# A change to a kernel

A Trainium2 kernel in raw Bass. Each change is traced through the code before it is run; then its result is given, and at the end why.

## The inputs

The reference program's inputs, by name, type and shape:

~~~text
x: float32 [16, 128, 1024]
ctx_4096: float32 [16, 128, 1024]
g_xattn: float32 [2]
g_ffn: float32 [2]
L0_xattn_Wq: float32 [128, 128]
L0_xattn_bq: float32 [128]
L0_xattn_Wk: float32 [128, 128]
L0_xattn_bk: float32 [128]
L0_xattn_Wv: float32 [128, 128]
L0_xattn_bv: float32 [128]
L0_xattn_Wo: float32 [128, 128]
L0_xattn_bo: float32 [128]
L0_ffn_gamma: float32 [1024]
L0_ffn_beta: float32 [1024]
L0_ffn_w1: float32 [1024, 1024]
L0_ffn_b1: float32 [1024]
L0_ffn_w3: float32 [1024, 1024]
L0_ffn_b3: float32 [1024]
L1_xattn_Wq: float32 [1024, 1024]
L1_xattn_bq: float32 [1024]
L1_xattn_Wk: float32 [1024, 1024]
L1_xattn_bk: float32 [1024]
L1_xattn_Wv: float32 [1024, 1024]
L1_xattn_bv: float32 [1024]
L1_xattn_interference: float32 [16, 4, 4]
L1_xattn_amp: float32 [1]
L1_xattn_Wo: float32 [1024, 1024]
L1_xattn_bo: float32 [1024]
L1_ffn_gate_w: float32 [2752, 1024]
L1_ffn_up_w: float32 [2752, 1024]
L1_ffn_down_w: float32 [1024, 2752]
L1_ffn_gate_a: float32 [16, 1024]
L1_ffn_gate_b: float32 [2752, 16]
L1_ffn_up_a: float32 [16, 1024]
L1_ffn_up_b: float32 [2752, 16]
L1_ffn_down_a: float32 [16, 2752]
L1_ffn_down_b: float32 [1024, 16]
~~~

## The kernel

This version passes the check below. Parts that the changes do not touch are left out, as marked.

~~~python
from contextlib import ExitStack
import concourse.bass as bass
from concourse import mybir
F32 = mybir.dt.float32
F32R = mybir.dt.float32r
BF16 = mybir.dt.bfloat16
I32 = mybir.dt.int32
ALU = mybir.AluOpType
ACT = mybir.ActivationFunctionType
AX = mybir.AxisListType
P = 128
B = 16
D = 1024
NK = D // P
EPS = 1e-5
class Scope:
    def __init__(self, nc, ctx, tag):
        self.nc, self.ctx, self.tag = nc, ctx, tag
        ctx.enter_context(nc.cleanup_on_exit())
    def sb(self, name, shape, dt=F32):
        return self.ctx.enter_context(self.nc.sbuf_tensor(f"{self.tag}_{name}", shape, dt))
    def ps(self, name, shape, dt=F32):
        return self.ctx.enter_context(self.nc.psum_tensor(f"{self.tag}_{name}", shape, dt))
    def sem(self, name):
        return self.nc.alloc_semaphore(name=f"{self.tag}_{name}")
# ... lines 26 to 29 left out
def wait_apart(eng, settled, *waits):
    waits = [(sem, value if isinstance(value, int) else eng.to_reg(value)) for sem, value in waits]
    eng.wait_ge(settled, 1)
    for sem, value in waits:
        eng.wait_ge(sem, value)
def window_attention(nc, x_in, ctx_in, gates, wq, wk, wv, wo, bq, bk, bv, bo, x_out):
    H, W = 8, 16
    HD = P // H
    G, NG = 32, P // 32
# ... lines 39 to 43 left out
    XS = 5
    with ExitStack() as ctx:
        s = Scope(nc, ctx, "w")
        x = s.sb("x", [P, XS, D])
        cond = s.sb("cond", [P, 2, D])
        xn = s.sb("xn", [P, D])
# ... lines 50 to 60 left out
        bias = s.sb("bias", [P, 4])
# ... lines 62 to 64 left out
        ident = s.sb("ident", [P, P])
# ... lines 66 to 71 left out
        st = s.sb("st", [P, 2, 6])
        mv = s.sb("mv", [P, 2])
        half = s.sb("half", [P, 1])
        rstd = s.sb("rstd", [P, 1])
# ... lines 76 to 80 left out
        tps = s.ps("tps", [P, D])
# ... lines 82 to 85 left out
        S = {n: s.sem(n) for n in names}
        xl = [s.sem(f"xl{i}") for i in range(XS)]
        cl = [s.sem(f"cl{i}") for i in range(2)]
        vld = [s.sem(f"vld{i}") for i in range(2)]
        block = ctx.enter_context(nc.Block())
# ... lines 91 to 99 left out
            def load_x(n):
                past(sp, "res", n - XS + 1)
                sp.dma_start(x[:, n % XS, :], x_in[n]).then_inc(xl[n % XS], 16)
# ... lines 103 to 187 left out
                pool.tensor_tensor(rstd[:, :], mv[:, 1:2], half[:, :], ALU.pow).then_inc(S["rstd"], 1)
# ... lines 189 to 241 left out
                dve.tensor_scalar(mv[:, 1:2], mv[:, 1:2], EPS, None, ALU.add).then_inc(S["aggr"], 1)
# ... lines 243 to 245 left out
                dve.tensor_scalar(xn[:, :], x[:, n % XS, :], mv[:, 0:1], rstd[:, 0:1], ALU.subtract, ALU.mult).then_inc(S["xn"], 1)
# ... lines 247 to 290 left out
                dve.tensor_reduce(sm[:, :], scu, AX.X, ALU.add).then_inc(S["sum"], 1)
                dve.wait_ge(S["sum"], n + 1)
                dve.reciprocal(rs[:, :], sm[:, :]).then_inc(S["rcp"], 1)
            def normalize(b):
                dve.wait_ge(S["pvo"], b + 1)
                dve.wait_ge(S["rcp"], b + 1)
                past(dve, "ot", b)
                dve.tensor_tensor(on[:, :].rearrange("p (i c) -> p i c", c=HD), pvp[:, :].rearrange("p (i c) -> p i c", c=HD),
                                  rs[:, :].unsqueeze(2).to_broadcast([P, NK * H, HD]), ALU.mult).then_inc(S["on"], 1)
            def result(b):
                dve.wait_ge(S["wo"], b + 1)
                past(dve, "out", 16 * b)
                dve.scalar_tensor_tensor(out=y[:, :], in0=pvp[:, :], scalar=bias[:, 3:4],
                                         in1=x[:, b % XS, :], op0=ALU.add, op1=ALU.add).then_inc(S["res"], 1)
# ... lines 305 to 330 left out
        def _(pe):
# ... lines 332 to 360 left out
            def turn(b):
                pe.wait_ge(S["ex"], b + 1)
                past(pe, "oe", b)
                for t in range(NK):
                    m = pe.transpose(tps[:, P * t:P * t + P], sc[:, t, :, :].rearrange("p h c -> p (h c)"), ident[:, :])
                m.then_inc(S["pt"], 1)
# ... lines 367 to 415 left out
def layer_norm_steps(nc, dve, S, n, src, st, mv, rstd_ready, tag=""):
    for c in range(2):
        dve.bn_stats(st[:, c, :], src[:, 512 * c:512 * c + 512]).then_inc(S["stats" + tag], 1)
    wait_apart(dve, S["c1"], (S["stats" + tag], 2 * n + 2))
    dve.bn_aggr(mv[:, :], st[:, :, :]).then_inc(S["aggr" + tag], 1)
    dve.wait_ge(S["aggr" + tag], 2 * n + 1)
    dve.tensor_scalar(mv[:, 1:2], mv[:, 1:2], EPS, None, ALU.add).then_inc(S["aggr" + tag], 1)
    dve.wait_ge(rstd_ready, n + 1)
def quantized_ffn_queries(nc, x_in, gates, gamma, beta, w1, b1, w3, b3, x_out, wq_in, bq, mixing, amp, q_out):
    QMAX = 127.0
    MAGIC = 1.5 * 2 ** 23
    M = mixing.shape[2]
    NW = 2 * NK
    with ExitStack() as ctx:
# ... lines 430 to 432 left out
        rows = s.sb("rows", [P, 4, D])
        qwh = s.sb("qwh", [P, NK, NK, P], F32R)
        qwl = s.sb("qwl", [P, NK, NK, P], F32R)
        xt = [s.sb(f"xt{i}", [P, 2, NK, 2 * P], F32R) for i in range(2)]
# ... lines 437 to 442 left out
        xn = s.sb("xn", [P, D])
# ... lines 444 to 448 left out
        ident = s.sb("ident", [P, P])
# ... lines 450 to 453 left out
        mt = s.sb("mt", [P, NK, M])
        am = s.sb("am", [P, 2])
        braw = s.sb("braw", [P, NK])
        bmix = s.sb("bmix", [P, NK])
        g = s.sb("g", [P, 2])
        wm = s.sb("wm", [P, 2, 3])
        st = s.sb("st", [P, 2, 6])
        mv = s.sb("mv", [P, 2])
        sty = s.sb("sty", [P, 2, 6])
        mvy = s.sb("mvy", [P, 2])
        half = s.sb("half", [P, 1])
        magic = s.sb("magic", [P, 1])
        rstd = s.sb("rstd", [P, 2])
        sx = s.sb("sx", [P, 2, 2])
        sv = s.sb("sv", [P, 2])
        raw = [h, u, r, v]
        mix = y[:, :].rearrange("p (k g m) -> p k g m", k=NK, m=M)
# ... lines 471 to 474 left out
        tps = s.ps("tps", [P, 4, P])
        gps = s.ps("gps", [P, 2, 512])
# ... lines 477 to 481 left out
        S = {n: s.sem(n) for n in names}
        qo = [s.sem(f"qo{i}") for i in range(2)]
        wld = [s.sem(f"wld{i}") for i in range(4)]
        qld = [s.sem(f"qld{i}") for i in range(4)]
        block = ctx.enter_context(nc.Block())
        def queries_at(b):
# ... lines 488 to 491 left out
            first = 0 if b % 2 else NK // 2
            return [((b - 3) // 2, n) for n in range(first, first + NK // 2)]
        @block.sync
        def _(sp):
# ... lines 496 to 499 left out
            def load_x(n):
                sp.wait_ge(S["xl"], 16 * n)
                sp.dma_start(x[:, n % 4, :], x_in[n]).then_inc(S["xl"], 16)
# ... lines 503 to 548 left out
        def _(pool):
            pool.memset(half[:, :], -0.5)
            pool.memset(magic[:, :], MAGIC).then_inc(S["magic"], 1)
            pool.memset(ones[:, :], 1.0)
            pool.memset(gm[:, :, :], 1.0)
            pool.memset(ident[:, :], 0.0).then_inc(S["c1"], 1)
            pool.wait_ge(S["c1"], 1)
            pool.affine_select(out=ident[:, :], in_=ident[:, :], compare_op=ALU.not_equal, fill=1.0, base=0,
                               pattern=[[-1, P]], channel_multiplier=1)
            pool.affine_select(out=gm[:, :, :], in_=gm[:, :, :], compare_op=ALU.is_ge, fill=0.0, base=0,
                               pattern=[[-M, P // M], [0, M]], channel_multiplier=1).then_inc(S["c1"], 1)
            pool.wait_ge(S["c1"], 2)
            pool.affine_select(out=gm[:, :, :], in_=gm[:, :, :], compare_op=ALU.is_ge, fill=0.0, base=M - 1,
                               pattern=[[M, P // M], [0, M]], channel_multiplier=-1)
            pool.tensor_copy(identb[:, :], ident[:, :]).then_inc(S["c1"], 1)
            def power(n):
                pool.wait_ge(S["aggr"], 2 * n + 2)
                pool.tensor_tensor(rstd[:, 0:1], mv[:, 1:2], half[:, :], ALU.pow).then_inc(S["rstd"], 1)
            def power_y(n):
                pool.wait_ge(S["aggry"], 2 * n + 2)
                pool.tensor_tensor(rstd[:, 1:2], mvy[:, 1:2], half[:, :], ALU.pow).then_inc(S["rstdy"], 1)
            power(0)
            power(1)
            for b in range(B):
                if b:
                    power_y(b - 1)
                if b + 2 < B:
                    power(b + 2)
            power_y(B - 1)
        @block.scalar
        def _(act):
# ... lines 580 to 583 left out
            def weights(n):
                i, ob = n // NK, n % NK
                act.wait_ge(S["wt"], n + 1)
                act.copy(wt[:, i, :, P * ob:P * ob + P], tb[:, :, :]).then_inc(S["wte"], 1)
                act.wait_ge(S["dg"], n + 1)
                if i:
                    act.activation(swb[:, 1, P * ob:P * ob + P], sbc[:, n % 2, :], ACT.Copy, scale=g[:, 1:2]).then_inc(S["swb"], 1)
                else:
                    act.copy(swb[:, 0, P * ob:P * ob + P], sbc[:, n % 2, :]).then_inc(S["swb"], 1)
# ... lines 593 to 632 left out
            def high(n, a):
                act.wait_ge(S["tt"], 2 * n + a + 1)
                if n >= 4:
                    act.wait_ge(S["g"], NK * (n // 2 - 1))
                act.copy(xt[n // 2 % 2][:, 0, 4 * a:4 * a + 4, P * (n % 2):P * (n % 2) + P], tps[:, :, :]).then_inc(S["th"], 1)
# ... lines 638 to 671 left out
        def _(dve):
# ... lines 673 to 694 left out
                dve.tensor_scalar(am[:, 1:2], am[:, 0:1], 0.1, None, ALU.mult).then_inc(S["am"], 1)
                dve.wait_ge(S["am"], 1)
                dve.tensor_scalar(mt[:, :, :], mt[:, :, :], am[:, 1:2], None, ALU.mult).then_inc(S["mt"], 1)
# ... lines 698 to 702 left out
                dve.tensor_tensor(mixf, mixf, ident[:, :].unsqueeze(1).to_broadcast([P, NK, P]), ALU.add).then_inc(S["mix"], 1)
# ... lines 704 to 725 left out
            def norm(n):
                dve.wait_ge(S["xr"], n)
                dve.scalar_tensor_tensor(out=h[:, :], in0=x[:, n % 4, :], scalar=mv[:, 0:1], in1=rows[:, 0, :],
                                         op0=ALU.subtract, op1=ALU.mult).then_inc(S["y2"], 1)
                dve.wait_ge(S["y2"], n + 1)
                dve.wait_ge(S["rstd"], n + 1)
                dve.scalar_tensor_tensor(out=h[:, :], in0=h[:, :], scalar=rstd[:, 0:1], in1=rows[:, 1, :],
                                         op0=ALU.mult, op1=ALU.add).then_inc(S["y3"], 1)
            def with_bias(n):
                dve.wait_ge(S["y2"], n + 1)
                dve.tensor_tensor(x[:, n % 4, :], x[:, n % 4, :], rows[:, 3, :], ALU.add).then_inc(S["xb"], 1)
            def scales(to, inv, n, done):
                dve.wait_ge(S[done + "m"], n)
                dve.tensor_scalar(to, to, 1.0 / QMAX, 1e-8, ALU.mult, ALU.max).then_inc(S[done], 1)
# ... lines 740 to 745 left out
            def quant_x(n):
                dve.wait_ge(S["xr"], n + 1)
                dve.wait_ge(S["tx"], n)
                dve.tensor_scalar(xq[:, :], u[:, :], MAGIC, QMAX, ALU.subtract, ALU.min).then_inc(S["xq"], 1)
            def scale_h(n):
                dve.wait_ge(S["mm1"], n + 1)
                dve.wait_ge(S["vr"], n)
                dve.scalar_tensor_tensor(out=v[:, :], in0=ps1[:, :], scalar=sx[:, n % 2, 0:1], in1=swb[:, 0, :],
                                         op0=ALU.mult, op1=ALU.mult).then_inc(S["hs"], 1)
                dve.wait_ge(S["hs"], n + 1)
                dve.tensor_tensor(v[:, :], v[:, :], rows[:, 2, :], ALU.add).then_inc(S["hb"], 1)
# ... lines 757 to 761 left out
            def quant_v(n):
                dve.wait_ge(S["vr"], n + 1)
                dve.wait_ge(S["tv"], n)
                dve.tensor_scalar(vq[:, :], r[:, :], MAGIC, QMAX, ALU.subtract, ALU.min).then_inc(S["vq"], 1)
            def result(n):
                dve.wait_ge(S["mm2"], n + 1)
                dve.wait_ge(S["out"], 16 * n)
                dve.scalar_tensor_tensor(out=y[:, :], in0=ps2[:, :], scalar=sv[:, 0:1], in1=swb[:, 1, :],
                                         op0=ALU.mult, op1=ALU.mult).then_inc(S["t2"], 1)
                dve.wait_ge(S["t2"], n + 1)
                dve.wait_ge(S["xb"], n + 1)
                dve.tensor_tensor(y[:, :], y[:, :], x[:, n % 4, :], ALU.add).then_inc(S["res"], 1)
# ... lines 774 to 776 left out
            def norm_y(n):
                dve.wait_ge(S["rstdy"], n + 1)
                dve.wait_ge(S["tt"], 2 * n)
                dve.tensor_scalar(xn[:, :], y[:, :], mvy[:, 0:1], rstd[:, 1:2], ALU.subtract, ALU.mult).then_inc(S["xn"], 1)
            def low(n, a):
                to = xt[n // 2 % 2][:, :, 4 * a:4 * a + 4, P * (n % 2):P * (n % 2) + P]
                dve.wait_ge(S["th"], 2 * n + a + 1)
                dve.tensor_tensor(to[:, 1, :, :], tps[:, :, :], to[:, 0, :, :], ALU.subtract).then_inc(S["tl"], 1)
# ... lines 785 to 796 left out
            for b in range(B):
                if b + 1 < B:
                    scale_x(b + 1)
                if b:
                    result(b - 1)
# ... lines 802 to 804 left out
                    stats_y(b - 1)
                scale_v(b)
                if b:
                    norm_y(b - 1)
                if b + 2 < B:
                    stats_x(b + 2)
# ... lines 811 to 824 stand in the diff
            low(B - 1, 0)
            low(B - 1, 1)
        @block.tensor
        def _(pe):
            pe.wait_ge(S["c1"], 3)
            def turn(of):
                for k in range(NK):
                    m = pe.transpose(tb[:, k, :], of[:, P * k:P * k + P], identb[:, :])
                return m
            def weights(n):
                pe.wait_ge(S["wq"], n + 1)
                pe.wait_ge(S["wte"], n)
                turn(xq).then_inc(S["wt"], 1)
                pe.wait_ge(S["dge"], n + 1)
                pe.wait_ge(S["swb"], n)
                pe.matmul(sbc[:, n % 2, :], ones[:, :], diag[:, n % 2, :], start=True, stop=True).then_inc(S["dg"], 1)
            def query_weights(n):
# ... lines 842 to 845 left out
                m.then_inc(S["wp"], 1)
            for n in range(NW):
                weights(n)
                if n == 0:
                    pe.wait_ge(S["mix"], 1)
                    for k in range(NK):
                        m = pe.matmul(gps[:, 0, k:k + 1], mixf[:, k, :], braw[:, k:k + 1], start=True, stop=True)
                    m.then_inc(S["bp"], 1)
                if n % 2:
                    query_weights(n // 2)
            def product(out, lhs, i, sem):
# ... lines 857 to 860 left out
                m.then_inc(S[sem], 1)
            def turn_x(n):
# ... lines 863 to 865 left out
                turn(xq).then_inc(S["tx"], 1)
# ... lines 867 to 870 left out
            def turn_v(n):
                pe.wait_ge(S["vq"], n + 1)
                pe.wait_ge(S["txe"], min(n + 2, B))
                turn(vq).then_inc(S["tv"], 1)
# ... lines 875 to 878 left out
            def turn_y(n, a):
                pe.wait_ge(S["xn"], n + 1)
# ... lines 881 to 884 left out
            def queries(c, n):
                pe.wait_ge(S["tl"], 4 * c + 4)
                if c == 0 and n == 0:
                    pe.wait_ge(S["bm"], 1)
                pe.wait_ge(S["ge"], max(NK * c + n - 1, 0))
# ... lines 890 to 915 left out
                turn_v(b)
                for c, n in Q[3:]:
                    queries(c, n)
                second_product(b)
            for a in range(2):
                turn_y(B - 1, a)
# ... lines 922 to 928 stand in the diff
    with ExitStack() as ctx:
        s = Scope(nc, ctx, tag)
        xh = s.sb("xh", [P, NK, TOK], F32R)
        xl = s.sb("xl", [P, NK, TOK], F32R)
        wraw = [s.sb(f"wraw{i}", [P, D]) for i in range(2)]
# ... lines 934 to 940 stand in the diff
        gm = s.sb("gm", [P, P // M, M])
        ident = s.sb("ident", [P, P])
# ... lines 943 to 958 stand in the diff
        def _(sp):
# ... lines 960 to 976 stand in the diff
                wait_apart(sp, S["c1"], (S["ge"], NC * n + NC), (S["out"], 16 * n))
                sp.dma_start(out.rearrange("b p n t -> n p b t")[n],
                             y[:, i, :].rearrange("p (b t) -> p b t", t=P)).then_inc(S["out"], 16)
            with sp.Fori(0, NB // 2 - 1) as j:
                for i in range(2):
                    wait_apart(sp, S["c1"], (S["wld"], 32 * j + 16 * i + 32), (S["wp"], 2 * j + i + 1))
                    load_w(2 * j + 2 + i, i)
                    store(2 * j + i, i)
            store(NB - 2, 0)
            store(NB - 1, 1)
# ... lines 987 to 994 stand in the diff
            pool.affine_select(out=ident[:, :], in_=ident[:, :], compare_op=ALU.not_equal, fill=1.0, base=0,
                               pattern=[[-1, P]], channel_multiplier=1)
            pool.affine_select(out=gm[:, :, :], in_=gm[:, :, :], compare_op=ALU.is_ge, fill=0.0, base=0,
                               pattern=[[-M, P // M], [0, M]], channel_multiplier=1).then_inc(S["c1"], 1)
# ... lines 999 to 1035 stand in the diff
            dve.wait_ge(S["c1"], 3)
            dve.tensor_scalar(am[:, 1:2], am[:, 0:1], 0.1, None, ALU.mult).then_inc(S["am"], 1)
            dve.wait_ge(S["am"], 1)
            dve.tensor_scalar(mt[:, :, :], mt[:, :, :], am[:, 1:2], None, ALU.mult).then_inc(S["mt"], 1)
            dve.wait_ge(S["mt"], 1)
            for k in range(NK):
                dve.tensor_tensor(mix[:, k, :, :], gm[:, :, :], mt[:, k, :].unsqueeze(1).to_broadcast([P, P // M, M]),
                                  ALU.mult).then_inc(S["mg"], 1)
# ... lines 1044 to 1098 stand in the diff
                for k in range(NK):
                    m = pe.matmul(wps[:, k, :], wraw[i][:, P * k:P * k + P],
# ... lines 1101 to 1122 stand in the diff
                    weights(2 * j + 2 + i, i)
                    products(2 * j + 1 + i, 1 - i)
            products(NB - 1, 1)
def lane_attention(nc, q_in, kv_in, x_in, gates, wot, bo, x_out):
    U = 8
    HD = P // U
    M = 4
    VW = 32
    SCALE = HD ** -0.5
    TURN, ATTEND, BACK = 2, 3, 4
    EVENTS = list("SSSSSSOSWSV")
    RING = len(EVENTS)
    with ExitStack() as ctx:
        s = Scope(nc, ctx, "a")
# ... lines 1137 to 1139 left out
        kv = [s.sb(f"kv{i}", [P, 2 * NK, P]) for i in range(2)]
# ... lines 1141 to 1154 left out
        ident = s.sb("ident", [P, P])
# ... lines 1156 to 1159 left out
        tps = s.ps("tps", [P, U, P])
# ... lines 1161 to 1165 left out
        S = {n: s.sem(n) for n in names}
        block = ctx.enter_context(nc.Block())
        def schedule(first, last):
# ... lines 1169 to 1178 left out
            for k, (ev, c, _) in enumerate(own):
                at = k + len(before) - 2
# ... lines 1181 to 1194 left out
        LAST = RING - 1
# ... lines 1196 to 1204 left out
        def _(sp):
            sp.dma_start(g[:, 0:1], everywhere(gates[1:2], P)).then_inc(S["consts"], 16)
# ... lines 1207 to 1242 left out
        def _(pool):
# ... lines 1244 to 1274 left out
        def _(act):
# ... lines 1276 to 1289 left out
            def body(b, par, first, last):
                for ev, c, k, holder in schedule(first, last):
                    if ev == "S":
                        if not (first and c < TURN):
                            i, _, cc = lagging(b, c, TURN)
                            evac_t(i, cc)
                        if not (first and c < ATTEND):
                            i, _, cc = lagging(b, c, ATTEND)
# ... lines 1298 to 1315 left out
        def _(dve):
# ... lines 1317 to 1328 left out
            def normalize(i, b, c, par):
                dve.wait_ge(S["ot"], i + 1)
                o = ops[:, 0:2 * P].rearrange("p (u w) -> p u w", w=VW)
                dve.reciprocal(rs[:, c % 2, :], o[:, :, HD:HD + 1].rearrange("p u a -> p (u a)")).then_inc(S["rcp"], 1)
                dve.wait_ge(S["rcp"], i + 1)
                if c == 0 and (not isinstance(b, int) or b):
                    dve.wait_ge(S["oh"], b - 1)
                dve.tensor_tensor(on[par][:, P * c:P * c + P].rearrange("p (h d m) -> p h m d", h=2, m=M),
                                  o[:, :, 0:HD].rearrange("p (h m) d -> p h m d", m=M),
                                  rs[:, c % 2, :].rearrange("p (h m) -> p h m", m=M).unsqueeze(3).to_broadcast([P, 2, M, HD]),
                                  ALU.mult).then_inc(S["on"], 1)
# ... lines 1340 to 1342 left out
            def result(n, sl):
                dve.wait_ge(S["w"], n + 1)
                dve.wait_ge(S["xb"], n + 1)
                dve.wait_ge(S["out"], 16 * n)
                dve.tensor_tensor(y[:, :], rflat[:, sl, :], xb[:, :], ALU.add).then_inc(S["res"], 1)
# ... lines 1348 to 1379 left out
        def _(pe):
# ... lines 1381 to 1386 left out
            def scores(b, par, c, sl):
# ... lines 1388 to 1390 left out
                for a in range(2):
                    rows = slice(64 * a, 64 * a + 64)
# ... lines 1393 to 1395 left out
            def turn(i, c):
                pe.wait_ge(S["ex"], i + 1)
                pe.wait_ge(S["te"], i)
                for u in range(U):
                    m = pe.transpose(tps[:, u, :], e[:, c % 4, u, :], ident[:, :])
                m.then_inc(S["t"], 1)
# ... lines 1402 to 1431 left out
            def body(b, par, first, last):
                for ev, c, k, holder in schedule(first, last):
# ... lines 1434 to 1436 left out
                    if ev == "S":
                        scores(b, par, c, sl)
                        if not (first and c < TURN):
                            i, _, cc = lagging(b, c, TURN)
                            turn(i, cc)
                        if not (first and c < ATTEND):
                            i, bb, cc = lagging(b, c, ATTEND)
                            attend(i, par if c >= ATTEND else 1 - par, cc, bb)
                        if not (first and c < BACK):
                            i, _, cc = lagging(b, c, BACK)
# ... lines 1447 to 1455 left out
            n = NK * (B - 1)
            for k in range(NK, NK + BACK):
                if k - TURN < NK:
                    turn(n + k - TURN, k - TURN)
                if k - ATTEND < NK:
                    attend(n + k - ATTEND, 1, k - ATTEND, B - 1)
# ... lines 1462 to 1498 stand in the diff
    LAST = NF - 1
    REST = HID - LAST * P
    NC = TOK // 512
    NT = TOK // P
    TC = 512 // P
    R3 = gate_a.shape[0]
# ... lines 1505 to 1507 left out
    SLOT = 2 * D
    with ExitStack() as ctx:
        s = Scope(nc, ctx, "g")
        base = -(-nc.sbuf_base // 32) * 32
        ctx.enter_context(nc.sbuf_tensor("g_arena", [P, LAST * SLOT + D], F32R))
        def at(name, slot, shape):
            return nc.alloc_sbuf_tensor_at(f"g_{name}", shape, F32R, offset=base + int(4 * SLOT * slot))
        xs = [at(f"xs{c}", 4 * c, [P, 2, NK, 512]) for c in range(NC)]
        wt = [[at(f"wt{m}{i}", 16 + 2 * i + m, [P, 2, D]) for i in range(2)] for m in range(2)]
        la = at("la", 20, [P, D])
        lb = at("lb", 20.5, [P, D])
        sl = [at(f"sl{i}", 21 + i * 0.1875, [P, 3, P]) for i in range(2)]
        wd = [at(f"wd{f}", f, [P, 2, D]) for f in range(LAST)]
        wdl = at("wdl", LAST, [P, D])
        h0 = at("h0", 16, [P, RING, 2, 256])
        raw = [s.sb(f"raw{m}", [P, D]) for m in range(3)]
# ... lines 1524 to 1526 left out
        ident = s.sb("ident", [P, P])
        g = s.sb("g", [P, 2])
        st = s.sb("st", [P, 2, 6])
        mv = s.sb("mv", [P, 2])
        half = s.sb("half", [P, 1])
        rstd = s.sb("rstd", [P, 1])
        sg, hf = act_out[:, 0, :], act_out[:, 1, :]
        res = [xb[0][:, :], xb[1][:, :], raw[0][:, :], act_out[:, :, :].rearrange("p a n -> p (a n)")]
        ps = s.ps("ps", [P, 8, 512])
        gps = ps[:, 0:4, :].rearrange("p (b m) n -> p b m n", m=2)
        wps = ps[:, 4:6, :].rearrange("p a n -> p (a n)")
        tps = ps[:, 6:8, :].rearrange("p a n -> p (a n)")
# ... lines 1539 to 1543 left out
        S = {n: s.sem(n) for n in names}
        xld = [s.sem(f"xld{i}") for i in range(2)]
        wld = [s.sem(f"wld{m}") for m in range(3)]
        dld = [s.sem(f"dld{i}") for i in range(2)]
        hst = [s.sem(f"hst{i}") for i in range(2)]
        hld = [s.sem(f"hld{i}") for i in range(RING)]
        rld = [s.sem(f"rld{t}") for t in range(TC)]
        out_s = [s.sem(f"out{t}") for t in range(TC)]
        block = ctx.enter_context(nc.Block())
# ... lines 1553 to 1556 left out
        def parts(f, m):
# ... lines 1558 to 1560 left out
        def stored(n):
# ... lines 1562 to 1571 left out
        def _(sp):
            def load_x(n):
                if n >= 2:
                    sp.wait_ge(S["xt"], n - 1)
                sp.dma_start(xb[n % 2][:, :], x_in[n]).then_inc(xld[n % 2], 16)
            def load_factors(f, i):
                if not isinstance(f, int) or f >= 2:
                    wait_apart(sp, S["c1"], (S["sld"], 48 * f), (S["wp"], merged(f - 2, 2) + 1))
# ... lines 1580 to 1715 left out
        def _(pool):
# ... lines 1717 to 1727 left out
                pool.tensor_tensor(rstd[:, :], mv[:, 1:2], half[:, :], ALU.pow).then_inc(S["rstd"], 1)
            def low(f, i, m):
                pool.wait_ge(S["wh"], parts(f, m) + 1)
                pool.tensor_tensor(wt[m][i][:, 1, :], raw[m][:, :], wt[m][i][:, 0, :], ALU.subtract).then_inc(S["wl"], 1)
# ... lines 1732 to 1756 left out
        def _(act):
# ... lines 1758 to 1761 left out
            def high(f, i, m):
                act.wait_ge(S["wa"], merged(f, m) + 1)
                if not isinstance(f, int) or f >= 2:
                    act.wait_ge(S["gu"], NC * (f - 1))
                act.copy(wt[m][i][:, 0, :], raw[m][:, :]).then_inc(S["wh"], 1)
# ... lines 1767 to 1778 left out
            def gated(f, i, c):
# ... lines 1780 to 1782 left out
                if is_last(f):
                    src, rows = gps[0:P - REST, c % 2, 0, :], slice(P - REST, P)
                else:
                    src, rows = gps[:, c % 2, 0, :], slice(0, P)
# ... lines 1787 to 1815 left out
        def _(dve):
            def normalize(n):
                dve.wait_ge(xld[n % 2], 16 * (n // 2) + 16)
                layer_norm_steps(nc, dve, S, n, xb[n % 2], st, mv, S["rstd"])
                dve.tensor_scalar(xb[n % 2][:, :], xb[n % 2][:, :], mv[:, 0:1], rstd[:, 0:1],
                                  ALU.subtract, ALU.mult).then_inc(S["xn"], 1)
# ... lines 1822 to 1838 left out
            def gated(f, i, c):
# ... lines 1840 to 1842 left out
                if is_last(f):
                    src, rows = gps[P - REST:P, c % 2, 0, :], slice(P - REST, P)
                else:
                    src, rows = gps[:, c % 2, 1, :], slice(0, P)
# ... lines 1847 to 1881 left out
            def result(q, t):
                n = TC * q + t
                dve.wait_ge(S["pd"], NP * q + NP - 1 + t // 2)
                dve.wait_ge(rld[t], 16 * q + 16)
                dve.tensor_tensor(res[t], ps[:, BANK[t]:BANK[t] + 2, :].rearrange("p a n -> p (a n)"), res[t],
                                  ALU.add).then_inc(S["res"], 1)
# ... lines 1888 to 1891 left out
        def _(pe):
            pe.wait_ge(S["c1"], 2)
            def turn(n):
                pe.wait_ge(S["xn"], n + 1)
                if n:
                    pe.wait_ge(S["xtl"], n)
                for k in range(NK):
                    m = pe.transpose(tps[:, P * k:P * k + P], xb[n % 2][:, P * k:P * k + P], ident[:, :])
                m.then_inc(S["xt"], 1)
            def merge(f, i, m):
# ... lines 1902 to 1912 left out
                w.then_inc(S["wp"], 1)
# ... lines 1914 to 1923 left out
            pe.wait_ge(S["consts"], 16 * 4)
# ... lines 1925 to 1930 left out
            def step(f, i):
                first = isinstance(f, int) and f == 0
                for c in range(NC):
                    n = NC * f + c
                    if first:
                        pe.wait_ge(S["xtl"], TC * c + TC)
                    if c == 0:
                        pe.wait_ge(S["wl"], parts(f, 0) + 1 if is_last(f) else parts(f, 1) + 1)
# ... lines 1939 to 1947 left out
            def down_piece(q, p, tile):
# ... lines 1949 to 1952 left out
                for t in (0, 1) if p % 2 == 0 else (2, 3):
                    if f == 0:
# ... lines 1955 to 1958 left out
                        elif t == 1:
                            pe.wait_ge(S["xtl"], NT)
                        else:
                            pe.wait_ge(S["hf"], NC * NF + t - 3)
                    cols = slice(P * (t % 2), P * (t % 2) + P)
                    for o in range(2):
                        os = slice(512 * o, 512 * o + 512)
                        to = ps[:, BANK[t] + o, :]
# ... lines 1967 to 1969 left out
                        else:
                            for a, (l, r) in enumerate(((0, 0), (0, 1), (1, 0))):
# ... lines 1972 to 1976 left out
            with pe.Fori(1, NC) as q:
                for p in range(NP):
                    down_piece(q, p, h)
def gated_decoder(nc, a, out):
    def scratch(name, shape):
        return nc.dram_tensor(name, shape, F32, kind="Internal").ap()
    x1, x2, x3 = (scratch(f"x{i}", (B, P, D)) for i in (1, 2, 3))
    x, cond = a["x"], a["ctx_4096"]
    w = {n: a[f"L0_xattn_{n}"] for n in ("Wq", "Wk", "Wv", "Wo", "bq", "bk", "bv", "bo")}
    window_attention(nc, x, cond, a["g_xattn"], w["Wq"], w["Wk"], w["Wv"], w["Wo"],
                     w["bq"], w["bk"], w["bv"], w["bo"], x1)
    f = {n: a[f"L0_ffn_{n}"] for n in ("gamma", "beta", "w1", "b1", "w3", "b3")}
    q = scratch("q", (B, P, NK, P))
    kv = scratch("kv", (B, P, 2 * NK, P))
# ... lines 1991 to 2003 stand in the diff
def kernel(**inputs):
    import numpy as _np
    import concourse.bacc as _bacc
    from concourse import mybir as _mybir
    from concourse.bass_utils import run_bass_kernel_spmd as _run
    v = {name: _np.asarray(value) for name, value in inputs.items()}
    for name in ["L0_xattn_W" + n for n in "qkvo"] + ["L1_xattn_Wo"] + ["L1_ffn_" + n for n in
                 ("gate_w", "up_w", "down_w", "gate_b", "up_b", "down_b")]:
        v[name] = v[name].T
    v["L1_xattn_Wkv"] = _np.concatenate([v.pop("L1_xattn_Wk"), v.pop("L1_xattn_Wv")])
    v["L1_xattn_bkv"] = _np.concatenate([v.pop("L1_xattn_bk"), v.pop("L1_xattn_bv")]).reshape(-1, 128).T
    v["L1_xattn_bq"] = v["L1_xattn_bq"].reshape(-1, 128).T
    heads, lanes, _ = v["L1_xattn_interference"].shape
    channels = v["L1_xattn_Wq"].shape[0] // (heads * lanes)
    per = 128 // (channels * lanes)
    mixing = v["L1_xattn_interference"].reshape(heads // per, per, 1, lanes, lanes).transpose(1, 2, 3, 0, 4)
    v["L1_xattn_interference"] = _np.broadcast_to(mixing, (per, channels, lanes, heads // per, lanes)).reshape(
# ... lines 2021 to 2023 left out
    for name, value in v.items():
        value = _np.ascontiguousarray(value)
        arrays[f"in_{name}_dram"] = value
        args[name] = nc.dram_tensor(f"in_{name}_dram", value.shape, _mybir.dt.from_np(value.dtype), kind="ExternalInput").ap()
    out = nc.dram_tensor("out_0_dram", v["x"].shape, _mybir.dt.from_np(v["x"].dtype), kind="ExternalOutput").ap()
    gated_decoder(nc, args, out)
    r = _run(nc, [arrays], core_ids=[0])
    return r.results[0]["out_0_dram"]
~~~

## The check

Each version is built for the chip and then run in the instruction-level simulator with its race detector on. The run must end, and the outputs must be finite and agree with the reference within bounds. A version can fail by a data race, a semaphore race, a deadlock, NaN or inf, wrong values, a read of memory that it has not written, or a refusal by the build. The simulator fills memory that was never written with NaN and refuses most reads of bytes that still belong to an earlier tile.

## Change 1, to the kernel above

~~~diff
--- before.py
+++ after.py
@@ -811,14 +811,14 @@
                 quant_v(b)
                 if b + 2 < B:
                     norm(b + 2)
+                if b:
+                    low(b - 1, 0)
                 if b + 1 < B:
                     scale_h(b + 1)
                 if b:
-                    low(b - 1, 0)
+                    low(b - 1, 1)
                 if b + 2 < B:
                     with_bias(b + 2)
-                if b:
-                    low(b - 1, 1)
             result(B - 1)
             stats_y(B - 1)
             norm_y(B - 1)
@@ -922,7 +922,12 @@
             for n in range(NK):
                 queries(B // 2 - 1, n)
 TOK = B * P
-def projections(nc, tag, x_in, norm_x, w, bias, mixing, amp, out):
+def projections(nc, tag, x_in, w, bias, mixing, amp, out, left, right, out_left, out_right):
+    jobs = [(a, o, (0, 1, 0)) for a, o in zip(left, out_left)] + [(a, o, (0, 0, 1)) for a, o in zip(right, out_right)]
+    widths = [a.shape[0] * a.shape[1] // P for a, _, _ in jobs]
+    starts = [sum(widths[:n]) for n in range(len(jobs))]
+    def flat(rows):
+        return rows.rearrange("r n -> (r n)").rearrange("(p c) -> p c", p=P)
     NB = w.shape[0] // P
     M = mixing.shape[2]
     NC = TOK // 512
@@ -934,7 +939,6 @@
         wh = [s.sb(f"wh{i}", [P, NK, P], F32R) for i in range(2)]
         wl = [s.sb(f"wl{i}", [P, NK, P], F32R) for i in range(2)]
         x = s.sb("x", [P, 2, D])
-        xn = s.sb("xn", [P, 2, D]) if norm_x else None
         y = s.sb("y", [P, 2, TOK])
         mt = s.sb("mt", [P, NK, M])
         mix = s.sb("mix", [P, NK, P // M, M])
@@ -943,16 +947,17 @@
         am = s.sb("am", [P, 2])
         braw = s.sb("braw", [P, NB])
         bmix = s.sb("bmix", [P, NB])
-        st = s.sb("st", [P, 2, 6])
-        mv = s.sb("mv", [P, 2])
-        half = s.sb("half", [P, 1]) if norm_x else None
-        rstd = s.sb("rstd", [P, 1])
+        factors = s.sb("factors", [P, sum(widths)])
+        parts = s.sb("parts", [P, 2, sum(widths)], F32R)
         wps = s.ps("wps", [P, NK, P])
         gps = s.ps("gps", [P, NC, 512])
-        bps = s.ps("bps", [P, NB])
-        tps = gps[:, :, :].rearrange("p (s c) n -> p s (c n)", s=2)
+        tps2 = s.ps("tps", [P, D])
+        bps = gps[:, 0, 0:NB]
+        def turned(n):
+            return tps2[:, :] if n % 2 or n >= 12 else gps[:, 2:4, :].rearrange("p c n -> p (c n)")
         xld = [s.sem(f"xld{i}") for i in range(2)]
-        names = ("consts c1 am mt mg mix stats aggr rstd xn xt xth xtl wld wp wh wl bp bm g ge out").split()
+        names = ("consts c1 am mt mg mix xt xth xtl wld wp wh wl bp bm g ge out "
+                 "factors high low stacks").split()
         S = {n: s.sem(n) for n in names}
         block = ctx.enter_context(nc.Block())
         @block.sync
@@ -960,17 +965,17 @@
             sp.dma_start(mt[:, :, :], mixing).then_inc(S["consts"], 16)
             sp.dma_start(am[:, 0:1], everywhere(amp, P)).then_inc(S["consts"], 16)
             sp.dma_start(braw[:, :], bias).then_inc(S["consts"], 16)
-            def load_x(n, i):
-                sp.dma_start(x[:, i, :], x_in[n]).then_inc(xld[i], 16)
-            load_x(0, 0)
-            load_x(1, 1)
-            with sp.Fori(0, B // 2 - 1) as j:
-                for i in range(2):
-                    wait_apart(sp, S["c1"], (xld[i], 16 * j + 16), (S["xn" if norm_x else "xt"], 2 * j + i + 1))
-                    load_x(2 * j + 2 + i, i)
+            def load_x(n):
+                if n >= 2:
+                    sp.wait_ge(S["xt"], n - 1)
+                sp.dma_start(x[:, n % 2, :], x_in[n]).then_inc(xld[n % 2], 16)
             def load_w(n, i):
                 sp.dma_start(wraw[i][:, :], w.rearrange("(o p) n -> o p n", p=P)[n]).then_inc(S["wld"], 16)
+            load_x(0)
+            load_x(1)
             load_w(0, 0)
+            for n in range(2, B):
+                load_x(n)
             sp.wait_ge(S["wld"], 16)
             load_w(1, 1)
             def store(n, i):
@@ -987,8 +992,6 @@
             sp.wait_ge(S["out"], 16 * NB)
         @block.gpsimd
         def _(pool):
-            if norm_x:
-                pool.memset(half[:, :], -0.5)
             pool.memset(gm[:, :, :], 1.0)
             pool.memset(ident[:, :], 0.0).then_inc(S["c1"], 1)
             pool.wait_ge(S["c1"], 1)
@@ -999,37 +1002,51 @@
             pool.wait_ge(S["c1"], 2)
             pool.affine_select(out=gm[:, :, :], in_=gm[:, :, :], compare_op=ALU.is_ge, fill=0.0, base=M - 1,
                                pattern=[[M, P // M], [0, M]], channel_multiplier=-1).then_inc(S["c1"], 1)
-            if norm_x:
-                with pool.Fori(0, B) as n:
-                    pool.wait_ge(S["aggr"], 2 * n + 2)
-                    pool.tensor_tensor(rstd[:, :], mv[:, 1:2], half[:, :], ALU.pow).then_inc(S["rstd"], 1)
         @block.scalar
         def _(act):
-            with act.Fori(0, B) as n:
-                act.wait_ge(S["xt"], n + 1)
-                act.copy(xh[:, :, bass.ts(n, P)], tps[:, n % 2, :].rearrange("p (k t) -> p k t", t=P)).then_inc(S["xth"], 1)
+            for (a, _, _), at, width in zip(jobs, starts, widths):
+                act.dma_start(factors[:, at:at + width], flat(a)).then_inc(S["factors"], 16)
+            def high(c):
+                for n in range(4 * c, 4 * c + 4):
+                    act.wait_ge(S["xt"], n + 1)
+                    act.copy(xh[:, :, P * n:P * n + P], turned(n).rearrange("p (k t) -> p k t", t=P)).then_inc(S["xth"], 1)
             def weights(n, i):
                 act.wait_ge(S["wp"], n + 1)
                 if not isinstance(n, int) or n >= 2:
                     act.wait_ge(S["g"], NC * (n - 1))
                 act.copy(wh[i][:, :, :], wps[:, :, :]).then_inc(S["wh"], 1)
+            def result(n, i, c):
+                slot_free = [(S["out"], 16 * (n - 1))] if c == 0 and not (isinstance(n, int) and n < 2) else []
+                wait_apart(act, S["c1"], (S["g"], NC * n + c + 1), *slot_free)
+                act.activation(y[:, i, bass.ts(c, 512)], gps[:, c, :], ACT.Identity,
+                               bias=bmix[:, bass.ts(n, 1)]).then_inc(S["ge"], 1)
             def results(n, i):
                 for c in range(NC):
-                    slot_free = [(S["out"], 16 * (n - 1))] if c == 0 and not (isinstance(n, int) and n < 2) else []
-                    wait_apart(act, S["c1"], (S["g"], NC * n + c + 1), *slot_free)
-                    act.activation(y[:, i, bass.ts(c, 512)], gps[:, c, :], ACT.Identity,
-                                   bias=bmix[:, bass.ts(n, 1)]).then_inc(S["ge"], 1)
+                    result(n, i, c)
+            high(0)
             weights(0, 0)
             act.wait_ge(S["bp"], 1)
-            act.copy(bmix[:, :], bps[:, :]).then_inc(S["bm"], 1)
+            act.copy(bmix[:, :], bps).then_inc(S["bm"], 1)
             act.wait_ge(S["bm"], 1)
-            weights(1, 1)
-            results(0, 0)
+            for c in range(NC):
+                if c + 1 < NC:
+                    high(c + 1)
+                if c == 2:
+                    weights(1, 1)
+                    act.wait_ge(S["factors"], 16 * len(jobs))
+                    act.copy(parts[:, 0, :], factors[:, :]).then_inc(S["high"], 1)
+                result(0, 0, c)
+            act.wait_ge(S["low"], 1)
+            for (a, o, which), at, width in zip(jobs, starts, widths):
+                R = a.shape[0]
+                for i, part in enumerate(which):
+                    act.dma_start(flat(o[R * i:R * i + R, :]), parts[:, part, at:at + width].bitcast(F32)).then_inc(S["stacks"], 16)
             with act.Fori(0, NB // 2 - 1) as j:
                 for i in range(2):
                     weights(2 * j + 2 + i, i)
                     results(2 * j + 1 + i, 1 - i)
             results(NB - 1, 1)
+            act.wait_ge(S["stacks"], 16 * 3 * len(jobs))
         @block.vector
         def _(dve):
             dve.wait_ge(S["consts"], 48)
@@ -1044,55 +1061,34 @@
             dve.wait_ge(S["mg"], NK)
             dve.tensor_tensor(mix[:, :, :, :].rearrange("p k g m -> p k (g m)"), mix[:, :, :, :].rearrange("p k g m -> p k (g m)"),
                               ident[:, :].unsqueeze(1).to_broadcast([P, NK, P]), ALU.add).then_inc(S["mix"], 1)
-            def normalize(n, i, j):
-                dve.wait_ge(xld[i], 16 * j + 16)
-                layer_norm_steps(nc, dve, S, n, x[:, i, :], st, mv, S["rstd"])
-                if not (isinstance(n, int) and n < 2):
-                    dve.wait_ge(S["xt"], n - 1)
-                dve.tensor_scalar(xn[:, i, :], x[:, i, :], mv[:, 0:1], rstd[:, 0:1], ALU.subtract, ALU.mult).then_inc(S["xn"], 1)
-            def rest(n, i):
-                dve.wait_ge(S["xth"], n + 1)
-                dve.tensor_tensor(xl[:, :, bass.ts(n, P)], tps[:, i, :].rearrange("p (k t) -> p k t", t=P),
-                                  xh[:, :, bass.ts(n, P)], ALU.subtract).then_inc(S["xtl"], 1)
-            if norm_x:
-                normalize(0, 0, 0)
-                with dve.Fori(0, B // 2 - 1) as j:
-                    normalize(2 * j + 1, 1, j)
-                    rest(2 * j, 0)
-                    normalize(2 * j + 2, 0, j + 1)
-                    rest(2 * j + 1, 1)
-                normalize(B - 1, 1, B // 2 - 1)
-                rest(B - 2, 0)
-                rest(B - 1, 1)
-            else:
-                with dve.Fori(0, B // 2) as j:
-                    for i in range(2):
-                        rest(2 * j + i, i)
+            def rest(c):
+                for n in range(4 * c, 4 * c + 4):
+                    dve.wait_ge(S["xth"], n + 1)
+                    dve.tensor_tensor(xl[:, :, P * n:P * n + P], turned(n).rearrange("p (k t) -> p k t", t=P),
+                                      xh[:, :, P * n:P * n + P], ALU.subtract).then_inc(S["xtl"], 1)
             def weights(n, i):
                 dve.wait_ge(S["wh"], n + 1)
                 dve.tensor_tensor(wl[i][:, :, :], wps[:, :, :], wh[i][:, :, :], ALU.subtract).then_inc(S["wl"], 1)
-            with dve.Fori(0, NB // 2) as j:
+            rest(0)
+            weights(0, 0)
+            for c in range(1, NC):
+                rest(c)
+            weights(1, 1)
+            dve.wait_ge(S["high"], 1)
+            dve.tensor_tensor(parts[:, 1, :], factors[:, :], parts[:, 0, :], ALU.subtract).then_inc(S["low"], 1)
+            with dve.Fori(1, NB // 2) as j:
                 for i in range(2):
                     weights(2 * j + i, i)
         @block.tensor
         def _(pe):
             pe.wait_ge(S["c1"], 3)
-            def turn(n, i, j):
-                if norm_x:
-                    pe.wait_ge(S["xn"], n + 1)
-                else:
-                    pe.wait_ge(xld[i], 16 * j + 16)
-                if not isinstance(n, int):
-                    pe.wait_ge(S["xtl"], n - 1)
-                src = xn[:, i, :] if norm_x else x[:, i, :]
+            def turn(n):
+                pe.wait_ge(xld[n % 2], 16 * (n // 2) + 16)
+                if n >= 2:
+                    pe.wait_ge(S["xtl"], n - 1 if n < 13 else n)
                 for k in range(NK):
-                    m = pe.transpose(tps[:, i, P * k:P * k + P], src[:, P * k:P * k + P], ident[:, :])
+                    m = pe.transpose(turned(n)[:, P * k:P * k + P], x[:, n % 2, P * k:P * k + P], ident[:, :])
                 m.then_inc(S["xt"], 1)
-            turn(0, 0, 0)
-            turn(1, 1, 0)
-            with pe.Fori(1, B // 2) as j:
-                for i in range(2):
-                    turn(2 * j + i, i, j)
             def weights(n, i):
                 pe.wait_ge(S["wld"], 16 * n + 16)
                 pe.wait_ge(S["wl"], n)
@@ -1101,22 +1097,34 @@
                                   mix[:, n % NK, :, :].rearrange("p g m -> p (g m)"), start=True, stop=True)
                 m.then_inc(S["wp"], 1)
             def products(n, i):
+                first = isinstance(n, int) and n == 0
                 pe.wait_ge(S["wl"], n + 1)
                 for c in range(NC):
-                    pe.wait_ge(S["ge"], NC * n + c - (NC - 1) if not isinstance(n, int) or n else 0)
+                    if first:
+                        pe.wait_ge(S["xtl"], 4 * c + 4)
+                        if c == 0:
+                            pe.wait_ge(S["bm"], 1)
+                        if c == 2:
+                            weights(1, 1)
+                    else:
+                        pe.wait_ge(S["ge"], NC * n + c - (NC - 1))
                     for k in range(NK):
+                        if first and c < NC - 1 and k % 2 == 0:
+                            turn(4 * c + 4 + k // 2)
                         for a, (l, r) in enumerate(((wh, xh), (wh, xl), (wl, xh))):
                             m = pe.matmul(gps[:, c, :], l[i][:, k, :], r[:, k, 512 * c:512 * c + 512],
                                           start=(k == 0 and a == 0), stop=(k == NK - 1 and a == 2))
                     m.then_inc(S["g"], 1)
+            turn(0)
+            turn(1)
+            turn(2)
             pe.wait_ge(S["mix"], 1)
             weights(0, 0)
+            turn(3)
             for n in range(NB):
                 m = pe.matmul(bps[:, n:n + 1], mix[:, n % NK, :, :].rearrange("p g m -> p (g m)"), braw[:, n:n + 1],
                               start=True, stop=True)
             m.then_inc(S["bp"], 1)
-            pe.wait_ge(S["xtl"], B)
-            weights(1, 1)
             products(0, 0)
             with pe.Fori(0, NB // 2 - 1) as j:
                 for i in range(2):
@@ -1462,37 +1470,6 @@
                 turn_back(n + k - BACK, k - BACK)
             outputs(B - 1, LAST % 2, 1)
             project(B - 1, (LAST + 1) % 2)
-def lora_stacks(nc, left, right, out_left, out_right):
-    jobs = [(a, o, (0, 1, 0)) for a, o in zip(left, out_left)] + [(a, o, (0, 0, 1)) for a, o in zip(right, out_right)]
-    widths = [a.shape[0] * a.shape[1] // P for a, _, _ in jobs]
-    starts = [sum(widths[:n]) for n in range(len(jobs))]
-    with ExitStack() as ctx:
-        s = Scope(nc, ctx, "l")
-        raw = s.sb("raw", [P, sum(widths)])
-        parts = s.sb("parts", [P, 2, sum(widths)], F32R)
-        loaded, high, low, stored = (s.sem(n) for n in ("loaded", "high", "low", "stored"))
-        block = ctx.enter_context(nc.Block())
-        def flat(rows):
-            return rows.rearrange("r n -> (r n)").rearrange("(p c) -> p c", p=P)
-        @block.sync
-        def _(sp):
-            for (a, _, _), at, w in zip(jobs, starts, widths):
-                sp.dma_start(raw[:, at:at + w], flat(a)).then_inc(loaded, 16)
-            sp.wait_ge(high, 1)
-            sp.wait_ge(low, 1)
-            for (a, o, which), at, w in zip(jobs, starts, widths):
-                R = a.shape[0]
-                for i, part in enumerate(which):
-                    sp.dma_start(flat(o[R * i:R * i + R, :]), parts[:, part, at:at + w].bitcast(F32)).then_inc(stored, 16)
-            sp.wait_ge(stored, 16 * 3 * len(jobs))
-        @block.scalar
-        def _(act):
-            act.wait_ge(loaded, 16 * len(jobs))
-            act.copy(parts[:, 0, :], raw[:, :]).then_inc(high, 1)
-        @block.vector
-        def _(dve):
-            dve.wait_ge(high, 1)
-            dve.tensor_tensor(parts[:, 1, :], raw[:, :], parts[:, 0, :], ALU.subtract).then_inc(low, 1)
 def swiglu_ffn(nc, x_in, gates, gate_wt, up_wt, down_wt, gate_a, up_a, gate_b, up_b, down_a, down_b, out):
     HID = gate_wt.shape[1]
     NF = -(-HID // P)
@@ -1991,13 +1968,13 @@
     mixing, amp = a["L1_xattn_interference"], a["L1_xattn_amp"]
     quantized_ffn_queries(nc, x1, a["g_ffn"], f["gamma"], f["beta"], f["w1"], f["b1"], f["w3"], f["b3"], x2,
                           a["L1_xattn_Wq"], a["L1_xattn_bq"], mixing, amp, q)
-    projections(nc, "kv", cond, False, a["L1_xattn_Wkv"], a["L1_xattn_bkv"], mixing, amp, kv)
-    lane_attention(nc, q, kv, x2, a["g_xattn"], a["L1_xattn_Wo"], a["L1_xattn_bo"], x3)
     rank, hid = a["L1_ffn_down_a"].shape
     names = ("gate_a", "up_a", "down_a", "gate_b", "up_b", "down_b")
     factors = [a["L1_ffn_" + n] for n in names]
     stacks = [scratch(n + "_stack", (3 * rank, f.shape[1])) for n, f in zip(names, factors)]
-    lora_stacks(nc, factors[:3], factors[3:], stacks[:3], stacks[3:])
+    projections(nc, "kv", cond, a["L1_xattn_Wkv"], a["L1_xattn_bkv"], mixing, amp, kv,
+                factors[:3], factors[3:], stacks[:3], stacks[3:])
+    lane_attention(nc, q, kv, x2, a["g_xattn"], a["L1_xattn_Wo"], a["L1_xattn_bo"], x3)
     gate_a, up_a, down_a, gate_b, up_b, down_b = stacks
     swiglu_ffn(nc, x3, a["g_ffn"], a["L1_ffn_gate_w"], a["L1_ffn_up_w"], a["L1_ffn_down_w"],
                gate_a, up_a, gate_b, up_b, down_a, down_b, out)
~~~

### Trace

1. The hunks in order.
   - `quantized_ffn_queries`, `_(dve)`: `low(b - 1, 0)` moves ahead of `scale_h(b + 1)`, and `low(b - 1, 1)` ahead of `with_bias(b + 2)`. Touches `xt`, `tps`, `th`, `tl`.
   - `projections` signature: jobs and `flat` come in from `lora_stacks`.
   - Buffers: `xn`, `st`, `mv`, `half`, `rstd` go. `factors`, `parts` come. `bps` becomes `gps[:, 0, 0:NB]`, `tps2` is a new PSUM tensor, and `turned(n)` picks either `gps` banks 2 and 3 or `tps2`.
   - Sync: the x loads are unrolled, each waiting on `xt`. `load_w(0, 0)` sits before the loads 2 to 15, `load_w(1, 1)` after them.
   - Pool: the norm code goes.
   - Act: `high(c)`, results of block 0 interleaved, factor loads and stack stores on its queue.
   - Dve: `rest(c)`, the first two `weights`, the low part.
   - Pe: `turn(n)` is spread through `products(0, 0)`, with `weights(1, 1)` at `c == 2`.
   - `lora_stacks` is removed, and the call order in `gated_decoder` changes.

2. The reorder in the FFN. `low(n, a)` waits `th >= 2n + a + 1`, supplied by `high(n, a)` on act, which waits for `tt`. Could act or pe need `hs`/`hb` of block b+1 before turning y of b-1? The deciding act and pe body lines are left out. In the printed part `turn_y` waits `xn`, which `norm_y(b - 1)` gives earlier on dve. No fault shows in the printed lines.

3. PSUM space in `projections`. `wps` is 8 x 128 x 4 = 4096 bytes, two banks. `gps` is 4 x 2048, four banks. `tps2` is 4096 bytes, two banks. The sum is eight banks, and `bps` takes none of its own. PSUM has exactly eight, so it fits.

4. Does a turn overwrite an unread one? Turns 0, 2, ..., 10 use `gps` banks 2 and 3. Turns 1, 3, ..., 11 and 12 to 15 use `tps2`. Turn 2 waits `xtl >= 1`, turn 3 waits `xtl >= 2`, turn 11 waits `xtl >= 10`, so each sees turn n-2 consumed. Turn 12 waits only 11, yet its slot was last used by turn 11, whose `rest` makes `xtl` 12. The line `pe.wait_ge(S["xtl"], 4 * c + 4)` at c = 2 already demands 12. Turns 13 to 15 wait n, which is the preceding turn. The slots are safe.

5. Does a product meet a turned tile in its bank? c = 0 and c = 1 write `gps` banks 0 and 1, and turns 4 to 11 use banks 2 and 3 or `tps2`. c = 2 writes bank 2 after `xtl >= 12`, so turns 8 and 10 are read out. Act reads bank 0 for its result while pe writes bank 1. The transposes inside an open group are in other banks, and the Trainium skill's PSUM page limits a first-matmul clear to its own bank and quadrants. `bps` in bank 0 is read by the bias copy, and `pe.wait_ge(S["bm"], 1)` precedes product c = 0. Closed.

6. x slots on sync. `load_x(n)` waits `xt >= n - 1`, so turn n-2, the last reader of slot n % 2, is finished. Turn n waits `xld[n % 2] >= 16 * (n // 2) + 16`: turn 4 wants 48, the third load in slot 0. The counts agree.

7. Start-up by hand. Pe: turn 0, turn 1, turn 2 (needs `xtl` 1), `mix`, `weights(0, 0)` (needs `wld` 16), turn 3 (needs `xtl` 2), biases. Dve computes `mix` before `rest(0)`, so nothing circles there. `wld` 16 comes from `load_w(0, 0)`, issued before the load loop. Act runs `high(0)` with `xt` 1 to 4, then `weights(0, 0)` with `wp` 1, then the `bm` copy. Dve gives `xtl` 4 and `wl` 1. Pe can enter `products(0, 0)`.

8. c = 0: pe waits `xtl >= 4` and `bm`, then turns 4, 5, 6, 7 at k = 0, 2, 4, 6. Turn 6 needs `xtl` 5, supplied by act's `high(1)` and dve's `rest(1)`, both reached. c = 1: `xtl >= 8`, then turns 8 to 11 likewise. Act's `high(2)` comes after `result(0, 0, 0)`, whose `g >= 1` was posted at the end of c = 0. At the end of c = 1, `xt` is 12, since each turn adds one and turns 0 to 11 have run.

9. c = 2: pe waits `xtl >= 12`, which is met. Then `if c == 2: weights(1, 1)` comes before the k loop, hence before turn 12. That call starts with `pe.wait_ge(S["wld"], 16 * n + 16)`, which for n = 1 means `wld >= 32`. Who supplies the second 16? It is `load_w(1, 1)` on sync.

10. Where is sync at that moment? Its order is `load_x(0)`, `load_x(1)`, `load_w(0, 0)`, `for n in range(2, B): load_x(n)`, `sp.wait_ge(S["wld"], 16)`, `load_w(1, 1)`. `load_x(13)` waits `xt >= 12` and passes. `load_x(14)` waits `xt >= 13`. The thirteenth increment of `xt` comes from turn 12.

11. Turn 12 is issued at `turn(4 * c + 4 + k // 2)` with c = 2, k = 0, after `weights(1, 1)` on the same pe stream. Pe holds on `wld` 32 with `xt` at 12, and sync holds on `xt` 13 with `wld` at 16. No other engine increments `wld` or `xt`: the later `load_w` calls stand in sync's own `Fori`, further down. The cycle does not depend on timing. Act stops in `high(3)` at `xt >= 13`, and dve in `rest(3)` at `xth >= 13`, so both wait behind it.

12. The remaining places, briefly. `factors` is awaited at the full 96 for six loads, and `parts` has its high half from act's copy before dve subtracts under `high >= 1`. The stores wait `low >= 1`. The bitcast keeps the DMA free of a cast, as the DMA page demands for act's queue. The growth of `factors` and `parts` depends on the ranks and is not summed here. `lane_attention` moves after the stack writes, which the store wait `16 * 3 * len(jobs)` completes.

13. Weighing. Slots, banks and factor handling close. The circle of step 11 is certain on every schedule and lies in `projections`: pe wants the second weight tile before turn 12, while sync will load that tile only after turn 13 (`load_x(15)` needs `xt` 14) and already stalls at `load_x(14)`. The forecast is a hang there.

Verdict before the run: it deadlocks (chance of passing: 3 in 100).

### Result

The version deadlocked.

~~~text
DeadlockException: Deadlock detected!
simulate(): machine quiescent with 17 timeline(s) still parked — deadlock:
  core 0 I-10684: parked on SemWait { wait: SyncWait { sync_type: semaphore, id: 108, ant_name: Some("kv_xt"), wait_mode: sem_ge_imm, wait_value: Some(13), wait_reg: None }, receive_overhead_ns: 0 }
  core 0 I-10818: parked on SemWait { wait: SyncWait { sync_type: semaphore, id: 108, ant_name: Some("kv_xt"), wait_mode: sem_ge_imm, wait_value: Some(13), wait_reg: None }, receive_overhead_ns: 8 }
  core 0 I-10990: parked on SemWait { wait: SyncWait { sync_type: semaphore, id: 109, ant_name: Some("kv_xth"), wait_mode: sem_ge_imm, wait_value: Some(13), wait_reg: None }, receive_overhead_ns: 7 }
[cut]
~~~

## Trying a fix

Steps 9 to 11 found it. The parked waits on `kv_xt` 13 and `kv_xth` 13 are their stopped `load_x(14)` and turn 12 chain; the cut hides the `wld` 32 wait. Moving `load_w(1, 1)` ahead of the x loop breaks the circle, and pe keeps its order.

~~~diff
--- before.py
+++ after.py
@@ -975,8 +975,8 @@
             load_x(1)
             load_w(0, 0)
+            sp.wait_ge(S["wld"], 16)
+            load_w(1, 1)
             for n in range(2, B):
                 load_x(n)
-            sp.wait_ge(S["wld"], 16)
-            load_w(1, 1)
             def store(n, i):
                 wait_apart(sp, S["c1"], (S["ge"], NC * n + NC), (S["out"], 16 * n))
~~~

`load_w(1, 1)` now waits only for the first weight load and fills the untouched `wraw[1]`, so pe reaches `wld` 32 and issues turn 12. Its increment still follows the first 16. Turns 13 to 15 then advance with `high(3)` and `rest(3)`, which precede both engines' second `weights`. The remaining risk is a race or wrong value that the hang hid in the products, stacks or later kernels; the printed counts close. Chance of passing: 87 in 100.

The patched version passed the check.

The run confirms that `load_w(1, 1)` ahead of the x loop ends the hang and that nothing it hid fails this check; the patched version was not run on a chip. The patch cures the fault and keeps the change. It gives up issuing loads 2 to 4 before the first weight tile has arrived; `load_x(5)` waits `xt >= 4`, and turn 3 stands behind `weights(0, 0)`, which needs that tile anyway. Moving only `load_x(14)` and `load_x(15)` behind `load_w(1, 1)` would break the circle too, but no run tested that.

## Why change 1 failed

The deciding rule comes from the code: each engine runs its stream in order, and each of the two waits stands before what would satisfy the other. The kernel before the change also loaded every x tile first, but pe finished all its turns before its `weights(1, 1)`, so no circle arose. A chip would hang too, by the code's own waits. Not run.

The trace in hindsight. The forecast was right. Steps 9 to 11 decided it, and step 11 also named the act and dve waits that the message shows. Step 1 says that each x load waits on `xt`; loads 0 and 1 do not, which changes nothing in the forecast.

Step 2 rested on left-out act and pe lines, and step 12 left the factor widths open. The patched version keeps the `low` reorder and both new buffers, so its pass settles those doubts for this check. The trace named no second fault, and the run showed none.

To carry over. When loads with slot-reuse waits are unrolled ahead of another load on one queue, and the consumer is interleaved to need that other load early, compare the counts: find the first load whose wait needs work that the consumer does only after the other load arrives.
